# A change to a kernel

A Trainium2 kernel in raw Bass for eight cores. Each change is traced through the code before it is run; then its result is given, and at the end why.

## The inputs

From the reference program:

~~~python
kernel_name = 'mk_adj_resnorm_d1_adj_r2_81babd'
_drawn_inputs = setup_inputs
def setup_inputs(seed: int=0):
    np.random.seed(seed)
    _w = jnp.asarray
    def _rec_inputs():
        import jax
        import jax.numpy as jnp
        _gk = jax.random.key(seed)
        x = -0.000929 + 1 * jax.random.normal(jax.random.fold_in(_gk, 1), (2048, 256), jnp.float32)
        _w = (1.0 + jnp.arange(2048, dtype=jnp.float32)) ** (-0.5)
        _w = _w / _w.mean()
        _pij = jnp.clip(0.0078125 * _w[:, None] * _w[None, :], 0.0, 1.0)
        _a = jax.random.uniform(jax.random.fold_in(_gk, 2), (2048, 2048)) < _pij
        _af = _a.astype(jnp.float32)
        _af = _af * jax.random.uniform(jax.random.fold_in(_gk, 3), (2048, 2048), jnp.float32, 0.05, 5.22011)
        adj = _af
        return (x, adj)
    x, adj = _rec_inputs()
    def _L0_gnn_setup():
        import jax, jax.numpy as jnp
        import numpy as np
        N = 1024
        HID = 256
        H = 8
        key = jax.random.key(seed)
        ks = jax.random.split(key, 8)
        x = jax.random.normal(ks[0], (N, HID), dtype=jnp.float32)
        sp = jax.random.normal(ks[1], (N, N), dtype=jnp.float32)
        zero_mask = jax.random.uniform(ks[2], (N, N)) < 0.2
        spatial_encoding = jnp.where(zero_mask, 0.0, sp)
        edge_encoding = jax.random.normal(ks[3], (N, N), dtype=jnp.float32)
        s = 1.0 / np.sqrt(HID)
        Wq = jax.random.normal(ks[4], (HID, HID * H), dtype=jnp.float32) * s
        Wk = jax.random.normal(ks[5], (HID, HID * H), dtype=jnp.float32) * s
        Wv = jax.random.normal(ks[6], (HID, HID * H), dtype=jnp.float32) * s
        Wout = jax.random.normal(ks[7], (HID * H, HID), dtype=jnp.float32) * (1.0 / np.sqrt(HID * H))
        return {'x': x, 'spatial_encoding': spatial_encoding, 'edge_encoding': edge_encoding, 'Wq': Wq, 'Wk': Wk, 'Wv': Wv, 'Wout': Wout}
    _L0_gnn_all = _L0_gnn_setup()
    _L0_gnn_in = {k: v for k, v in _L0_gnn_all.items() if k in ('Wq', 'Wk', 'Wv', 'Wout')}
    del _L0_gnn_all
    return {'x': x, 'adj': adj, 'L0_gnn_Wq': _L0_gnn_in['Wq'], 'L0_gnn_Wk': _L0_gnn_in['Wk'], 'L0_gnn_Wv': _L0_gnn_in['Wv'], 'L0_gnn_Wout': _L0_gnn_in['Wout']}
def setup_inputs(seed=0):
    import zlib
    import numpy as np
    out = dict(_drawn_inputs(seed))
    spreads = {}
    factors = {}
    for name, (base, spread) in spreads.items():
        noise = np.random.default_rng([zlib.crc32(name.encode()), seed]).standard_normal(out[name].shape)
        drawn = base * np.exp(spread * noise) if base else spread * noise
        out[name] = jnp.asarray(drawn.astype(out[name].dtype))
    for name, factor in factors.items():
        out[name] = (out[name] * factor).astype(out[name].dtype)
    return out
~~~

## The kernel

This version passes the check below. Parts that the changes do not touch are left out, as marked.

~~~python
from contextlib import ExitStack
import concourse.bass as bass
from concourse import mybir
F32 = mybir.dt.float32
F32R = mybir.dt.float32r
ALU = mybir.AluOpType
ACT = mybir.ActivationFunctionType
AX = mybir.AxisListType
CORES = 8
P = 128
BANK = 512
MASKED = -1000000.0
EPS = 1e-5
def build_program(n, d, H):
    nc = bass.Bass("TRN2", target_bir_lowering=False)
    R = n // H
    T = d // P
    ST = R // P
    CP = H // 2
    PAIRS = H // 2
    ITEMS = PAIRS * CP
    WIDE = ST * 2 * R
    HALF_SCALE = 0.5 * float(d) ** -0.5
    assert T == 2 and ST == 2 and 2 * R == BANK and 2 * d == BANK and H == CORES and CP == 4
# ... lines 25 to 28 left out
    wv = dram("wv", [CP, P, T * 2 * d])
# ... lines 30 to 38 left out
    def sem(name):
        return ctx.enter_context(nc.semaphore(name))
    LOGITS = 10
    m_hi, m_lo = sb("m_hi", [P, CP, T, BANK], F32R), sb("m_lo", [P, CP, T, BANK], F32R)
    wv_hi, wv_lo = sb("wv_hi", [P, CP, T, BANK], F32R), sb("wv_lo", [P, CP, T, BANK], F32R)
    bias = sb("bias", [P, CP, WIDE])
    qk_hi, qk_lo = sb("qk_hi", [P, 2, 2, 2, R], F32R), sb("qk_lo", [P, 2, 2, 2, R], F32R)
    z_hi, z_lo = sb("z_hi", [P, 2, 2, 2, R], F32R), sb("z_lo", [P, 2, 2, 2, R], F32R)
    logits = [sb(f"logits{u}", [P, WIDE]) for u in range(LOGITS)]
    p_hi = [sb(f"p_hi{h}", [P, ST, BANK], F32R) for h in range(2)]
    p_lo = [sb(f"p_lo{h}", [P, ST, BANK], F32R) for h in range(2)]
    xa_hi, xa_lo = sb("xa_hi", [P, WIDE], F32R), sb("xa_lo", [P, WIDE], F32R)
    xb_hi, xb_lo = sb("xb_hi", [P, WIDE], F32R), sb("xb_lo", [P, WIDE], F32R)
    staging, wo_raw = sb("staging", [P, WIDE]), sb("wo_raw", [P, T, d])
    wo_hi, wo_lo = sb("wo_hi", [P, T, d], F32R), sb("wo_lo", [P, T, d], F32R)
    acc = sb("acc", [P, ST, d])
    keymax = [sb(f"keymax{h}", [P, BANK]) for h in range(2)]
    maxes = [sb(f"maxes{h}", [P, R]) for h in range(2)]
    rowmax = sb("rowmax", [P, 2, ST])
    p_sum = [sb(f"p_sum{h}", [P, BANK]) for h in range(2)]
    ident, ones = sb("ident", [P, P]), sb("ones", [P, 2])
    keep, rdenom, weight = sb("keep", [P, ST]), sb("rdenom", [P, 2, ST]), sb("weight", [P, 2, ST])
    stats, moments = sb("stats", [P, ST, 6]), sb("moments", [P, ST, 2])
    eps, std, rstd = sb("eps", [P, 1]), sb("std", [P, ST]), sb("rstd", [P, ST])
# ... lines 63 to 68 stand in the diff
    ps = ctx.enter_context(nc.psum_tensor("ps_ring", [P, 5, BANK], F32))
# ... lines 70 to 76 stand in the diff
    wk_hi_ready, wk_lo_ready = sem("wk_hi_ready"), sem("wk_lo_ready")
    filled, evicted = sem("filled"), sem("evicted")
    mk_hi_ready, q_hi_ready, z_hi_ready = sem("mk_hi_ready"), sem("q_hi_ready"), sem("z_hi_ready")
    wv_hi_ready, wv_lo_ready = sem("wv_hi_ready"), sem("wv_lo_ready")
    xt_hi_ready, xt_lo_ready = sem("xt_hi_ready"), sem("xt_lo_ready")
    xn_hi_ready, xn_lo_ready = sem("xn_hi_ready"), sem("xn_lo_ready")
    wo_hi_ready, wo_lo_ready = sem("wo_hi_ready"), sem("wo_lo_ready")
    mask_ready, bias_ready, masks_joined = sem("mask_ready"), sem("bias_ready"), sem("masks_joined")
    keep_ps, keep_ready = sem("keep_ps"), sem("keep_ready")
# ... lines 86 to 92 stand in the diff
        sem("sums_joined"), sem("denom_ps"), sem("rdenom_ready"), sem("weight_ready"))
    y_ps, y_added = sem("y_ps"), sem("y_added")
    stats_ready, moments_ready, std_ready, rstd_ready, normed = (
        sem("stats_ready"), sem("moments_ready"), sem("std_ready"), sem("rstd_ready"), sem("normed"))
    stored = sem("stored")
# ... lines 98 to 103 stand in the diff
    def fill_numbers():
# ... lines 105 to 114 stand in the diff
    FILLS = fill_numbers()
    def fill(kind, i, j=0):
        return FILLS[kind, i, j]
    def bank_of(f, half):
        return sorted((2 * f % 5, (2 * f + 1) % 5))[half]
    def half_of(f, half):
# ... lines 121 to 129 left out
    def in_qk_home(i):
        return i in (ITEMS - 3, ITEMS - 1)
# ... lines 132 to 142 left out
        return (xb_hi, xb_lo) if p else (xa_hi, xa_lo)
    def xt_cut(p, part):
        return xt_of(p)[part][:, :].rearrange("p (t q) -> p t q", t=T)
    def xn_cut(part):
        return (xa_hi, xa_lo)[part][:, :].rearrange("p (h s e) -> p h s e", h=2, s=ST)
    def tile_no(i, h):
# ... lines 149 to 157 stand in the diff
        def load_xt(p):
            sp.dma_start(staging[:, :], x_t[p]).then_inc(xt_in, 16)
# ... lines 160 to 166 stand in the diff
            else:
                sp.wait_ge(wq_lo_ready, 1)
            sp.dma_start(wo_raw[:, :, :], wout[h]).then_inc(wo_in, 16)
        def load_wk(piece):
            c, blocks = wk_pieces[piece]
            sp.dma_start(wk_raw[c][:, blocks], wk_t[c, :, blocks]).then_inc(wk_in[piece], 16)
        def load_adj(c):
            sp.dma_start(bias[:, c, :], adj_t[c]).then_inc(adj_in[c], 16)
# ... lines 175 to 177 left out
        load_xt(0)
        load_wk(3)
        load_wk(4)
        for c in range(CP):
            load_adj(c)
        sp.wait_ge(xt_lo_ready, 1)
# ... lines 184 to 195 stand in the diff
            sp.wait_ge(xn_lo_ready, p)
            if p + 1 < PAIRS:
                load_xt(p + 1)
                if p > 1:
                    load_wo(2 * p - 2)
                    load_wo(2 * p - 1)
                sp.wait_ge(xt_lo_ready, p + 2)
# ... lines 203 to 207 left out
        for s in range(ST):
            sp.wait_ge(normed, s + 1)
            sp.dma_start(out[:, s, :], acc[:, s, :]).then_inc(stored, 16)
        sp.wait_ge(stored, 16 * ST)
    @block.tensor
    def _(pe):
# ... lines 214 to 220 left out
        def stage_m(c):
            f = fill("m", c)
            claim(f, 1)
            for piece, (pair, blocks) in enumerate(wk_pieces):
# ... lines 225 to 239 left out
                pe.wait_ge(wk_lo_ready, piece + 1)
# ... lines 241 to 244 left out
        def stage_q(i, k):
            p, c = divmod(i, CP)
# ... lines 247 to 264 left out
        def stage_s(i, h):
# ... lines 266 to 284 left out
        def stage_z(i, h):
            p = i // CP
            f = fill("z", i, h)
            def x_part(a, s, t):
                return xn_cut(a)[:, h, s, t * P:(t + 1) * P]
            claim(f, 0)
            pe.wait_ge(xn_lo_ready, p + 1)
            pe.wait_ge(p_hi_ready, tile_no(i, h) + 1)
            for at, t in enumerate(halves_of(f)):
                if at:
                    claim(f, 1)
                for a in range(2):
                    for s in range(ST):
                        pe.matmul(half_of(f, t), x_part(a, s, t), p_hi[h][:, s, :], start=a == s == 0, stop=False)
            pe.wait_ge(p_lo_ready, tile_no(i, h) + 1)
            for t in halves_of(f):
                for s in range(ST):
                    done = pe.matmul(half_of(f, t), x_part(0, s, t), p_lo[h][:, s, :], start=False, stop=s == ST - 1)
            done.then_inc(filled, 1)
        def o_product(i, k, t, a, b, e, **kw):
# ... lines 305 to 311 stand in the diff
            elif c == k == 0:
                pe.wait_ge(y_added, 2 * ST * p)
            pe.wait_ge(z_hi_ready, 2 * i + 2)
            for t in range(T):
# ... lines 316 to 326 stand in the diff
            for k in range(2):
                for a in range(2):
                    for e in range(T):
                        o_product(i, k, t, a, 0, e, start=False, stop=False)
            pe.wait_ge(evicted, fill("z", i, 1) + 1)
            for k in range(2):
# ... lines 333 to 335 left out
        def transpose_keymax(p, h):
            pe.wait_ge(max_steps[h], (p + 1) * STEPS)
            if h:
                pe.wait_ge(rowmax_ready, 2 * p + 1)
                if p == 0:
                    pe.wait_ge(maxes_ready, 1)
            elif p:
                pe.wait_ge(maxes_ready, 2 * p)
                if p > 1:
                    pe.wait_ge(rdenom_ready, p - 1)
            else:
                pe.wait_ge(keep_ready, 1)
            for s in range(ST):
                done = pe.transpose(ps_m[:, h * R + s * P:h * R + (s + 1) * P], keymax[h][:, s * P:(s + 1) * P],
                                    ident[:, :])
            done.then_inc(keymax_ps, 1)
        def spread_maxes(p, h):
            pe.wait_ge(rowmax_ready, 2 * p + h + 1)
            for s in range(ST):
                done = pe.transpose(ps_m[:, h * R + s * P:h * R + (s + 1) * P],
                                    rowmax[:, h, s:s + 1].to_broadcast([P, P]), ident[:, :])
            done.then_inc(maxes_ps, 1)
# ... lines 358 to 365 left out
        def sum_probs(p):
            pe.wait_ge(sums_joined, 2 * (p + 1))
            pe.wait_ge(maxes_ready, min(2 * p + 4, H))
            for h in range(2):
                for s in range(ST):
                    at = 2 * (ST * h + s)
                    done = pe.matmul(ps_m[:, at:at + 2], p_sum[h][:, s * P:(s + 1) * P], ones[:, :],
                                     start=True, stop=True)
            done.then_inc(denom_ps, 1)
# ... lines 375 to 386 left out
        def stage_last_y():
            p = LAST
            pe.wait_ge(wo_lo_ready, H)
            pe.wait_ge(evicted, fill("z", ITEMS - 1, 1) + 1)
# ... lines 391 to 407 left out
        stage_q(0, 0)
        stage_m(2)
        stage_q(0, 1)
        stage_m(3)
        for r in range(1, CP + 1):
            stage_q(r, 0)
            if r == CP:
                count_masked()
            stage_s(r - 1, 0)
            stage_q(r, 1)
            stage_s(r - 1, 1)
        transpose_keymax(0, 0)
        stage_s(CP, 0)
        spread_maxes(0, 0)
        stage_s(CP, 1)
# ... lines 423 to 430 stand in the diff
        stage_s(CP + 1, 1)
# ... lines 432 to 438 stand in the diff
                spread_maxes(p - 1, 1)
            stage_o(g - O_LAG, 0)
            if c == 0:
                sum_probs(p - 2)
            stage_q(g, 1)
            stage_o(g - O_LAG, 1)
            stage_s(g, 0)
            if c == 0:
                stage_y(p - 2, 0)
            stage_s(g, 1)
            if c == 0:
                stage_y(p - 2, 1)
            stage_z(g - Z_LAG, 0)
            if c == CP - 1:
                transpose_keymax(p, 0)
            stage_z(g - Z_LAG, 1)
# ... lines 455 to 465 stand in the diff
        for i in range(BY_DVE + 1, ITEMS):
# ... lines 467 to 475 stand in the diff
        def cut_wq():
            act.wait_ge(wq_in, 16)
            act.activation(wq_hi[:, :, :], wq_raw[:, :, :], ACT.Copy).then_inc(wq_hi_ready, 1)
        def cut_wk(piece):
            c, blocks = wk_pieces[piece]
            act.wait_ge(wk_in[piece], 16)
            if c >= 2:
                act.wait_ge(filled, fill("m", c - 2) + 1)
            act.activation(wk_hi[c % 2][:, blocks], wk_raw[c][:, blocks], ACT.Copy).then_inc(wk_hi_ready, 1)
        def cut_m(c):
            act.wait_ge(filled, fill("m", c) + 1)
            for half, banks in parts_of(fill("m", c)):
# ... lines 488 to 495 stand in the diff
            if p > 1:
                act.wait_ge(filled, fill("s", p * CP - 1, 1) + 1)
            act.activation(xt_of(p)[0][:, :], staging[:, :], ACT.Copy).then_inc(xt_hi_ready, 1)
        def cut_xn(p):
            act.wait_ge(xn_in, 16 * (p + 1))
            if p:
                act.wait_ge(filled, fill("z", p * CP - 1, 1) + 1)
            else:
                act.wait_ge(filled, fill("s", CP - 1, 1) + 1)
            act.activation(xa_hi[:, :], staging[:, :], ACT.Copy).then_inc(xn_hi_ready, 1)
        def cut_wo(p, h):
            act.wait_ge(wo_in, 16 * (2 * p + h + 1))
            if h == 0 and p == 0:
                act.wait_ge(filled, fill("m", CP - 1) + 1)
            elif h == 0:
                act.wait_ge(y_ps, 2 * p - 1)
            elif p == LAST:
                act.wait_ge(o_ps, 2 * (ITEMS - 1))
            else:
                act.wait_ge(o_ps, 2 * CP * (p + 1))
                if p == LAST - 1:
                    act.wait_ge(filled, fill("s", ITEMS - 1, 1) + 1)
            act.activation(wo_cut(p, h, 0), wo_raw[:, :, :], ACT.Copy).then_inc(wo_hi_ready, 1)
        def cut_q(i, k):
            f = fill("q", i, k)
            act.wait_ge(filled, f + 1)
            if i >= 2:
                before = {2: 0, 3: 1, 4: 2, 5: 4}.get(i, i - 1)
                act.wait_ge(filled, fill("s", before, 1) + 1)
            for half, banks in parts_of(f):
                done = act.activation(qk_of(i)[0][:, :, half, k, :].rearrange("p h t r -> p t h r"),
                                      ps[:, banks, :].rearrange("p t (h r) -> p t h r", h=2), ACT.Copy)
            done.then_inc(q_hi_ready, 1)
        def copy_maxes(p, h):
            act.wait_ge(maxes_ps, 2 * p + h + 1)
            if p:
# ... lines 532 to 541 stand in the diff
            if i:
                act.wait_ge(filled, fill("z", i - 1, h) + 1)
            act.activation(p_hi[h][:, :, :].rearrange("p s e -> p (s e)"), logits_of(i, h)[:, :],
                           ACT.Copy).then_inc(p_hi_ready, 1)
        def cut_z(i, h):
            f = fill("z", i, h)
            act.wait_ge(filled, f + 1)
            if i > BY_DVE + 1:
                act.wait_ge(o_ps, 2 * (i - 1))
            elif 0 < i <= BY_DVE:
                act.wait_ge(o_ps, 2 * i)
            for half, banks in parts_of(f):
                done = act.activation(z_of(i)[0][:, half, :, h, :],
                                      ps[:, banks, :].rearrange("p t (k r) -> p t k r", k=2), ACT.Copy)
            done.then_inc(z_hi_ready, 1)
        def cut_o(p):
            act.wait_ge(o_ps, 2 * CP * (p + 1))
            if p == LAST - 1:
                act.wait_ge(filled, fill("s", ITEMS - 1, 1) + 1)
            act.activation(o_cut(p, 0).rearrange("p t h r -> p t (h r)"), ps_o[:, :, :],
                           ACT.Copy).then_inc(o_hi_ready, 1)
        def cut_last_o(t):
            act.wait_ge(o_ps, 2 * (ITEMS - 1) + t + 1)
# ... lines 565 to 576 left out
        cut_m(1)
        cut_q(0, 0)
        cut_wk(4)
        cut_m(2)
        cut_q(0, 1)
        cut_m(3)
# ... lines 583 to 648 stand in the diff
            cut_p(i, 0)
            cut_z(i - 1, 1)
            exps(i, 1)
            cut_p(i, 1)
            if i == BY_DVE + 1:
                cut_wo(LAST, 0)
            cut_z(i, 0)
        act.wait_ge(const_steps, 3)
        act.activation(table_warm[:, :], ones[:, :], ACT.Sqrt)
        cut_z(ITEMS - 1, 1)
        cut_wo(LAST, 1)
        for t in range(T):
            cut_last_o(t)
        act.wait_ge(moments_ready, ST)
        act.activation(std[:, :], moments[:, :, 1], ACT.Sqrt, bias=eps[:, :]).then_inc(std_ready, 1)
    @block.gpsimd
# ... lines 665 to 670 stand in the diff
            pool.wait_ge(xn_hi_ready, p + 1)
            pool.tensor_tensor(xa_lo[:, :], staging[:, :], xa_hi[:, :], ALU.subtract).then_inc(xn_lo_ready, 1)
        def cut_wo(p, h):
            pool.wait_ge(wo_hi_ready, 2 * p + h + 1)
            pool.tensor_tensor(wo_cut(p, h, 1), wo_raw[:, :, :], wo_cut(p, h, 0),
                               ALU.subtract).then_inc(wo_lo_ready, 1)
        def cut_wv(c):
# ... lines 678 to 684 stand in the diff
            pool.wait_ge(adj_in[c], 16)
            pool.tensor_scalar(masks[c], bias[:, c, :], 0.0, None, ALU.is_equal).then_inc(mask_ready, 1)
        def join_masks(c):
            pool.wait_ge(mask_ready, c + 1)
            if c == 0:
                pool.tensor_tensor(all_masked[:, :], masks[c][:, 0:BANK], masks[c][:, BANK:WIDE],
                                   ALU.mult).then_inc(masks_joined, 1)
            else:
                for s in range(ST):
                    pool.wait_ge(masks_joined, 2 * c - 1 + s)
                    pool.tensor_tensor(all_masked[:, :], all_masked[:, :], masks[c][:, s * BANK:(s + 1) * BANK],
# ... lines 696 to 701 stand in the diff
        def sum_probs(i, h):
            p, c = divmod(i, CP)
            total, prob = p_sum[h], logits_of(i, h)
            pool.wait_ge(exp_ready, tile_no(i, h) + 1)
            if c == 0:
                if p:
# ... lines 708 to 719 stand in the diff
                           pattern=[[-1, P]], channel_multiplier=1).then_inc(const_steps, 1)
        pool.memset(eps[:, :], EPS)
        pool.memset(ones[:, :], 1.0).then_inc(const_steps, 1)
# ... lines 723 to 736 stand in the diff
        shift(1, 0)
        shift(1, 1)
        sum_probs(1, 0)
        sum_probs(1, 1)
# ... lines 741 to 748 stand in the diff
                cut_wo(p - 1, 0)
# ... lines 750 to 765 stand in the diff
    @block.vector
    def _(dve):
        def cut_wq():
            dve.wait_ge(wq_hi_ready, 1)
            dve.tensor_tensor(wq_lo[:, :, :], wq_raw[:, :, :], wq_hi[:, :, :], ALU.subtract).then_inc(wq_lo_ready, 1)
        def cut_wk(piece):
            c, blocks = wk_pieces[piece]
            dve.wait_ge(wk_hi_ready, piece + 1)
            dve.tensor_tensor(wk_lo[c % 2][:, blocks], wk_raw[c][:, blocks], wk_hi[c % 2][:, blocks],
                              ALU.subtract).then_inc(wk_lo_ready, 1)
# ... lines 776 to 781 left out
        def make_bias(c):
            dve.wait_ge(mask_ready, c + 1)
            dve.scalar_tensor_tensor(bias[:, c, :], masks[c], 0.5 * MASKED, bias[:, c, :],
                                     ALU.mult, ALU.add).then_inc(bias_ready, 1)
# ... lines 786 to 789 left out
        def cut_q(i, k):
            dve.wait_ge(q_hi_ready, 2 * i + k + 1)
            for half, banks in parts_of(fill("q", i, k)):
                hi, lo = (cut[:, :, half, k, :].rearrange("p h t r -> p t h r") for cut in qk_of(i))
                done = dve.tensor_tensor(lo, ps[:, banks, :].rearrange("p t (h r) -> p t h r", h=2), hi, ALU.subtract)
            done.then_inc(evicted, 1)
        def add_bias(i, h):
            c = i % CP
            f = fill("s", i, h)
            dve.wait_ge(filled, f + 1)
# ... lines 800 to 809 stand in the diff
            done.then_inc(evicted, 1)
        def join_maxes(i, h):
            p, c = divmod(i, CP)
            new, key = logits_of(i, h), keymax[h]
            dve.wait_ge(evicted, fill("s", i, h) + 1)
            if c == 0:
                if p:
                    dve.wait_ge(keymax_ps, 2 * (p - 1) + h + 1)
                dve.tensor_tensor(key[:, :], new[:, 0:BANK], new[:, BANK:WIDE], ALU.max).then_inc(max_steps[h], 1)
            else:
                for s in range(ST):
                    dve.wait_ge(max_steps[h], p * STEPS + 2 * c - 1 + s)
                    dve.tensor_tensor(key[:, :], key[:, :], new[:, s * BANK:(s + 1) * BANK],
                                      ALU.max).then_inc(max_steps[h], 1)
            if c == CP - 1:
                dve.wait_ge(max_steps[h], (p + 1) * STEPS - 1)
                dve.tensor_tensor(key[:, 0:R], key[:, 0:R], key[:, R:BANK], ALU.max).then_inc(max_steps[h], 1)
        def reduce_maxes(p, h):
            dve.wait_ge(keymax_ps, 2 * p + h + 1)
            if h:
                dve.wait_ge(maxes_ready, 2 * p + 1)
            dve.tensor_reduce(rowmax[:, h, :], ps_m[:, h * R:(h + 1) * R].rearrange("p (s k) -> p s k", s=ST), AX.X,
                              ALU.max).then_inc(rowmax_ready, 1)
        def shift(i, h):
            dve.wait_ge(maxes_ready, 2 * (i // CP) + h + 1)
            tile = logits_of(i, h)[:, :].rearrange("p (k q) -> p k q", q=R)
            dve.tensor_tensor(tile, tile, maxes[h][:, :].unsqueeze(1).to_broadcast([P, WIDE // R, R]),
                              ALU.subtract).then_inc(last_shifted, 1)
        def cut_p(i, h):
            dve.wait_ge(p_hi_ready, tile_no(i, h) + 1)
            dve.tensor_tensor(p_lo[h][:, :, :].rearrange("p s e -> p (s e)"), logits_of(i, h)[:, :],
                              p_hi[h][:, :, :].rearrange("p s e -> p (s e)"),
                              ALU.subtract).then_inc(p_lo_ready, 1)
        def cut_z(i, h):
            dve.wait_ge(z_hi_ready, 2 * i + h + 1)
            for half, banks in parts_of(fill("z", i, h)):
                hi, lo = (cut[:, half, :, h, :] for cut in z_of(i))
                done = dve.tensor_tensor(lo, ps[:, banks, :].rearrange("p t (k r) -> p t k r", k=2), hi, ALU.subtract)
            done.then_inc(evicted, 1)
        def cut_o(p):
            dve.wait_ge(o_hi_ready, p + 1)
            hi, lo = (o_cut(p, part).rearrange("p t h r -> p t (h r)") for part in range(2))
            dve.tensor_tensor(lo, ps_o[:, :, :], hi, ALU.subtract).then_inc(o_lo_ready, 1)
        def cut_last_o(t):
# ... lines 854 to 863 stand in the diff
            if p:
                dve.wait_ge(weight_ready, p)
            dve.reciprocal(rdenom[:, :, :].rearrange("p h s -> p (h s)"),
                           ps_m[:, 0:4 * ST].rearrange("p (s o) -> p s o", o=2)[:, :, 0]).then_inc(rdenom_ready, 1)
        def make_weights(p):
# ... lines 869 to 873 left out
        def add_head(p, h):
            for s in range(ST):
# ... lines 876 to 881 left out
                dve.scalar_tensor_tensor(acc[:, s, :], ps_o[:, h, s * d:(s + 1) * d], weight[:, h, s:s + 1],
                                         acc[:, s, :], ALU.mult, ALU.add).then_inc(y_added, 1)
        def add_last(s, h):
# ... lines 885 to 888 left out
            dve.scalar_tensor_tensor(acc[:, s, :], ps[:, s, h * d:(h + 1) * d], weight[:, h, s:s + 1],
                                     acc[:, s, :], ALU.mult, ALU.add).then_inc(y_added, 1)
# ... lines 891 to 912 left out
        cut_q(0, 0)
# ... lines 914 to 916 left out
        cut_q(0, 1)
        make_bias(1)
        cut_m(3)
        for r in range(1, CP + 1):
            cut_q(r, 0)
            add_bias(r - 1, 0)
            join_maxes(r - 1, 0)
            if r == 1:
                make_bias(2)
# ... lines 926 to 992 stand in the diff
            cut_p(i, 0)
            shift(i, 1)
            cut_z(i - 1, 1)
            if i == BY_DVE + 1:
                add_head(LAST - 1, 1)
            cut_p(i, 1)
# ... lines 999 to 1004 stand in the diff
        make_weights(LAST)
        for t in range(T):
            cut_last_o(t)
        normalise()
    ctx.close()
    return nc
def kernel(x, adj, L0_gnn_Wq, L0_gnn_Wk, L0_gnn_Wv, L0_gnn_Wout):
    import numpy as np
    from concourse.bass_utils import run_bass_kernel_spmd
    x, adj, wq, wk, wv, wout = (np.asarray(a) for a in (x, adj, L0_gnn_Wq, L0_gnn_Wk, L0_gnn_Wv, L0_gnn_Wout))
    n, d = x.shape
    H = wq.shape[1] // d
    R, T, CP, ST, PAIRS = n // H, d // P, H // 2, n // H // P, H // 2
    lay = np.ascontiguousarray
    shared = {
        "wk_t": lay(wk.reshape(d, CP, 2, T, P).transpose(1, 4, 2, 3, 0)),
        "wv": lay(wv.reshape(T, P, CP, 2 * d).transpose(2, 1, 0, 3).reshape(CP, P, T * 2 * d)),
# ... lines 1022 to 1038 left out
~~~

## The check

Each version is built for the chip and then run in the instruction-level simulator with its race detector on. The run must end, and the outputs must be finite and agree with the reference within bounds. A version can fail by a data race, a semaphore race, a deadlock, NaN or inf, wrong values, a read of memory that it has not written, or a refusal by the build. The simulator fills memory that was never written with NaN and refuses most reads of bytes that still belong to an earlier tile.

## Change 1, to the kernel above

~~~diff
--- before.py
+++ after.py
@@ -63,6 +63,7 @@
     table_warm = sb("table_warm", [P, 2])
     wq_raw, wq_hi, wq_lo = wo_raw, wo_hi, wo_lo
     wk_raw = [raw[:, :].rearrange("p (k t e) -> p k t e", k=2, t=T) for raw in logits[LOGITS - CP:]]
+    wv_raw = logits[LOGITS - CP:]
     wk_hi, wk_lo = ([cut[:, :, :].rearrange("p k (t e) -> p k t e", t=T) for cut in cuts] for cuts in (p_hi, p_lo))
     masks = [wv_lo[:, c, :, :].rearrange("p t e -> p (t e)") for c in range(CP)]
     all_masked = p_sum[1]
@@ -70,7 +71,7 @@
     ps_m = ctx.enter_context(nc.psum_tensor("ps_misc", [P, BANK], F32))
     ps_o = ctx.enter_context(nc.psum_tensor("ps_o", [P, 2, BANK], F32))
     wq_in, wk_in = sem("wq_in"), [sem(f"wk_in{piece}") for piece in range(CP + 1)]
-    adj_in, wv_in = [sem(f"adj_in{c}") for c in range(CP)], sem("wv_in")
+    adj_in, wv_in = [sem(f"adj_in{c}") for c in range(CP)], [sem(f"wv_in{c}") for c in range(CP)]
     xt_in, xn_in, wo_in, res_in = sem("xt_in"), sem("xn_in"), sem("wo_in"), sem("res_in")
     const_steps = sem("const_steps")
     wq_hi_ready, wq_lo_ready = sem("wq_hi_ready"), sem("wq_lo_ready")
@@ -86,7 +87,8 @@
     max_steps = [sem(f"max_steps{h}") for h in range(2)]
     keymax_ps, rowmax_ready, maxes_ps, maxes_ready = (
         sem("keymax_ps"), sem("rowmax_ready"), sem("maxes_ps"), sem("maxes_ready"))
-    shifted, last_shifted, exp_ready, summed = sem("shifted"), sem("last_shifted"), sem("exp_ready"), sem("summed")
+    shifted, last_shifted, exp_ready = sem("shifted"), sem("last_shifted"), sem("exp_ready")
+    summed = [sem(f"summed{h}") for h in range(2)]
     p_hi_ready, p_lo_ready = sem("p_hi_ready"), sem("p_lo_ready")
     o_ps, o_hi_ready, o_lo_ready = sem("o_ps"), sem("o_hi_ready"), sem("o_lo_ready")
     sums_joined, denom_ps, rdenom_ready, weight_ready = (
@@ -98,6 +100,7 @@
     Z_LAG, O_LAG = CP, CP + 1
     LAST = PAIRS - 1
     BY_DVE = ITEMS - CP
+    BY_POOL_TILES = 2 * BY_DVE + 1
     STEPS = 2 * CP
     WARM_UPS = 8
     wk_pieces = [(0, slice(0, 1)), (0, slice(1, 2))] + [(c, slice(0, 2)) for c in range(1, CP)]
@@ -105,10 +108,12 @@
         order = [("m", 0, 0), ("m", 1, 0), ("q", 0, 0), ("m", 2, 0), ("q", 0, 1), ("m", 3, 0)]
         for r in range(1, CP + 1):
             order += [("q", r, 0), ("s", r - 1, 0), ("q", r, 1), ("s", r - 1, 1)]
-        order += [("s", CP, 0), ("s", CP, 1), ("q", CP + 1, 0), ("z", 0, 0), ("q", CP + 1, 1), ("z", 0, 1)]
+        order += [("s", CP, 0), ("s", CP, 1), ("q", CP + 1, 0), ("q", CP + 1, 1), ("z", 0, 0), ("z", 0, 1)]
         order += [("s", CP + 1, 0), ("s", CP + 1, 1), ("z", 1, 0), ("z", 1, 1)]
-        for g in range(CP + 2, ITEMS):
+        for g in range(CP + 2, ITEMS - 1):
             order += [("q", g, 0), ("q", g, 1), ("s", g, 0), ("s", g, 1), ("z", g - Z_LAG, 0), ("z", g - Z_LAG, 1)]
+        g = ITEMS - 1
+        order += [("q", g, 0), ("q", g, 1), ("s", g, 0), ("z", g - Z_LAG, 0), ("z", g - Z_LAG, 1), ("s", g, 1)]
         for i in range(BY_DVE, ITEMS):
             order += [("z", i, 0), ("z", i, 1)]
         return {name: at for at, name in enumerate(order)}
@@ -149,9 +154,12 @@
         return 2 * i + h
     def logits_of(i, h):
         return logits[tile_no(i, h) % LOGITS]
-    def sums_after(i, h):
+    def sums_after(i):
         p, c = divmod(i, CP)
-        return p * 2 * (2 * CP - 1) + (h + 1 if c == 0 else 2 + (c - 1) * 4 + 2 * (h + 1))
+        return p * (2 * CP - 1) + 2 * c + 1
+    def maxes_after(i):
+        p, c = divmod(i, CP)
+        return p * STEPS + 2 * c + (2 if c == CP - 1 else 1)
     block = ctx.enter_context(nc.Block())
     @block.sync
     def _(sp):
@@ -160,7 +168,8 @@
         def load_xn(p):
             sp.dma_start(staging[:, :], x_n[p]).then_inc(xn_in, 16)
         def load_wv(c):
-            sp.dma_start(staging[:, :], wv[c]).then_inc(wv_in, 16)
+            sp.wait_ge(wk_lo_ready, c + 2)
+            sp.dma_start(wv_raw[c][:, :], wv[c]).then_inc(wv_in[c], 16)
         def load_wo(h):
             if h:
                 sp.wait_ge(wo_lo_ready, h)
@@ -184,12 +193,9 @@
         load_xt(1)
         sp.dma_start(acc[:, :, :], x_res).then_inc(res_in, 16)
         load_wo(0)
+        for c in range(CP):
+            load_wv(c)
         sp.wait_ge(xt_lo_ready, 2)
-        load_wv(0)
-        for c in range(1, CP):
-            sp.wait_ge(wv_lo_ready, c)
-            load_wv(c)
-        sp.wait_ge(wv_lo_ready, CP)
         load_xn(0)
         load_wo(1)
         for p in range(1, PAIRS):
@@ -305,7 +311,7 @@
             c = i % CP
             return pe.matmul(ps_o[:, t, :], (wv_hi, wv_lo)[a][:, c, e, k * d + t * P:k * d + (t + 1) * P],
                              z_of(i)[b][:, e, k, :, :], **kw)
-        def stage_o(i, k):
+        def stage_o_high(i, k):
             p, c = divmod(i, CP)
             if p == 0:
                 pe.wait_ge(wv_lo_ready, c + 1)
@@ -316,11 +322,16 @@
                 for a in range(2):
                     for e in range(T):
                         o_product(i, k, t, a, 0, e, start=c == k == a == e == 0, stop=False)
+        def stage_o_low(i, k):
+            c = i % CP
             pe.wait_ge(evicted, fill("z", i, 1) + 1)
             for t in range(T):
                 for e in range(T):
                     done = o_product(i, k, t, 0, 1, e, start=False, stop=c == CP - 1 and k == 1 and e == T - 1)
             done.then_inc(o_ps, 1)
+        def stage_o(i, k):
+            stage_o_high(i, k)
+            stage_o_low(i, k)
         def stage_last_o(t):
             i = ITEMS - 1
             pe.wait_ge(z_hi_ready, 2 * i + 2)
@@ -423,8 +434,8 @@
         transpose_keymax(0, 1)
         stage_q(CP + 1, 0)
         spread_maxes(0, 1)
+        stage_q(CP + 1, 1)
         stage_z(0, 0)
-        stage_q(CP + 1, 1)
         stage_z(0, 1)
         stage_s(CP + 1, 0)
         stage_o(0, 0)
@@ -432,7 +443,7 @@
         stage_o(0, 1)
         stage_z(1, 0)
         stage_z(1, 1)
-        for g in range(CP + 2, ITEMS):
+        for g in range(CP + 2, ITEMS - 1):
             p, c = divmod(g, CP)
             stage_q(g, 0)
             if c == 0:
@@ -455,11 +466,24 @@
             if c == CP - 1:
                 transpose_keymax(p, 1)
                 spread_maxes(p, 0)
-        stage_o(BY_DVE - 1, 0)
+        g, i = ITEMS - 1, BY_DVE - 1
+        stage_q(g, 0)
+        stage_o(i - 1, 0)
+        stage_q(g, 1)
+        stage_o(i - 1, 1)
+        stage_s(g, 0)
+        stage_z(i, 0)
+        transpose_keymax(LAST, 0)
+        stage_z(i, 1)
+        spread_maxes(LAST, 0)
+        stage_s(g, 1)
+        stage_o(i, 0)
+        stage_o_high(i, 1)
+        transpose_keymax(LAST, 1)
+        stage_o_low(i, 1)
         spread_maxes(LAST, 1)
-        stage_o(BY_DVE - 1, 1)
+        stage_z(BY_DVE, 0)
         sum_probs(LAST - 1)
-        stage_z(BY_DVE, 0)
         stage_y(LAST - 1, 0)
         stage_z(BY_DVE, 1)
         stage_y(LAST - 1, 1)
@@ -467,9 +491,9 @@
             for j in range(2):
                 stage_z(i, j)
                 stage_o(i - 1, j)
-        sum_probs(LAST)
         stage_last_o(0)
         stage_last_o(1)
+        sum_probs(LAST)
         stage_last_y()
     @block.scalar
     def _(act):
@@ -488,8 +512,8 @@
                 done = act.activation(m_hi[:, c, half, :], ps[:, banks, :], ACT.Copy, scale=HALF_SCALE)
             done.then_inc(mk_hi_ready, 1)
         def cut_wv(c):
-            act.wait_ge(wv_in, 16 * (c + 1))
-            act.activation(wv_hi[:, c, :, :].rearrange("p t e -> p (t e)"), staging[:, :],
+            act.wait_ge(wv_in[c], 16)
+            act.activation(wv_hi[:, c, :, :].rearrange("p t e -> p (t e)"), wv_raw[c][:, :],
                            ACT.Copy).then_inc(wv_hi_ready, 1)
         def cut_xt(p):
             act.wait_ge(xt_in, 16 * (p + 1))
@@ -532,10 +556,10 @@
                 act.wait_ge(shifted, tile_no(p * CP - 1, h) + 1)
             act.activation(maxes[h][:, :], ps_m[:, h * R:(h + 1) * R], ACT.Copy).then_inc(maxes_ready, 1)
         def exps(i, h):
-            if i < BY_DVE:
+            if tile_no(i, h) < BY_POOL_TILES:
                 act.wait_ge(shifted, tile_no(i, h) + 1)
             else:
-                act.wait_ge(last_shifted, tile_no(i - BY_DVE, h) + 1)
+                act.wait_ge(last_shifted, tile_no(i, h) - BY_POOL_TILES + 1)
             act.activation(logits_of(i, h)[:, :], logits_of(i, h)[:, :], ACT.Exp, scale=2.0).then_inc(exp_ready, 1)
         def cut_p(i, h):
             act.wait_ge(exp_ready, tile_no(i, h) + 1)
@@ -583,66 +607,77 @@
         cut_wo(0, 0)
         for r in range(1, CP + 1):
             cut_q(r, 0)
-            if r == 3:
-                cut_wv(1)
-            if r == 4:
-                cut_wv(3)
-            cut_q(r, 1)
             if r == 1:
                 cut_xt(1)
-            if r == 2:
-                cut_wv(0)
-            if r == 3:
-                cut_wv(2)
+            elif r < CP:
+                cut_wv(2 * (r - 2))
+            cut_q(r, 1)
+            if 1 < r < CP:
+                cut_wv(2 * (r - 2) + 1)
+        copy_maxes(0, 0)
         cut_xn(0)
-        copy_maxes(0, 0)
         exps(0, 0)
         cut_p(0, 0)
         copy_maxes(0, 1)
         cut_q(CP + 1, 0)
-        cut_z(0, 0)
+        cut_q(CP + 1, 1)
         exps(0, 1)
         cut_p(0, 1)
-        cut_q(CP + 1, 1)
+        cut_z(0, 0)
         exps(1, 0)
         cut_p(1, 0)
         cut_z(0, 1)
         exps(1, 1)
         cut_p(1, 1)
         cut_z(1, 0)
-        cut_z(1, 1)
-        for g in range(CP + 2, ITEMS):
+        for g in range(CP + 2, ITEMS - 1):
             p, c = divmod(g, CP)
             i = g - Z_LAG
             if c == 0:
+                copy_maxes(p - 1, 0)
+            cut_z(i - 1, 1)
+            if c == 0:
+                cut_q(g, 0)
+                copy_maxes(p - 1, 1)
+                exps(i, 0)
+                cut_p(i, 0)
+                exps(i, 1)
+                cut_p(i, 1)
+                cut_q(g, 1)
                 cut_xn(p - 1)
-            cut_q(g, 0)
-            if c == 0:
-                copy_maxes(p - 1, 1)
-            if c == 1 and p > 1:
-                cut_wo(p - 1, 0)
-            exps(i, 0)
-            cut_p(i, 0)
-            cut_q(g, 1)
-            exps(i, 1)
-            cut_p(i, 1)
-            if c == 0:
                 cut_o(p - 2)
                 cut_wo(p - 2, 1)
-            if c == CP - 1 and p < LAST:
+            else:
+                if c == 1 and p > 1:
+                    cut_wo(p - 1, 0)
+                exps(i, 0)
+                cut_p(i, 0)
+                cut_q(g, 0)
+                exps(i, 1)
+                cut_p(i, 1)
+                cut_q(g, 1)
+            if c == CP - 1:
                 cut_xt(p + 1)
             cut_z(i, 0)
-            if c == CP - 1:
-                copy_maxes(p, 0)
-            cut_z(i, 1)
+        g, i = ITEMS - 1, BY_DVE - 1
+        cut_z(i - 1, 1)
+        exps(i, 0)
+        cut_p(i, 0)
+        cut_q(g, 0)
+        exps(i, 1)
+        cut_p(i, 1)
+        cut_q(g, 1)
+        cut_z(i, 0)
+        copy_maxes(LAST, 0)
+        cut_z(i, 1)
         cut_xn(LAST)
         exps(BY_DVE, 0)
         cut_p(BY_DVE, 0)
         copy_maxes(LAST, 1)
+        cut_o(LAST - 1)
+        cut_wo(LAST - 1, 1)
         exps(BY_DVE, 1)
         cut_p(BY_DVE, 1)
-        cut_o(LAST - 1)
-        cut_wo(LAST - 1, 1)
         cut_z(BY_DVE, 0)
         for i in range(BY_DVE + 1, ITEMS):
             exps(i, 0)
@@ -665,6 +700,8 @@
     def _(pool):
         def cut_xt(p):
             pool.wait_ge(xt_hi_ready, p + 1)
+            if p > 1:
+                pool.wait_ge(max_steps[1], maxes_after(p * CP - 1))
             pool.tensor_tensor(xt_of(p)[1][:, :], staging[:, :], xt_of(p)[0][:, :],
                                ALU.subtract).then_inc(xt_lo_ready, 1)
         def cut_xn(p):
@@ -678,7 +715,7 @@
             pool.wait_ge(masks_joined, 2 * CP - 1)
             pool.wait_ge(bias_ready, c + 1)
             pool.wait_ge(wv_hi_ready, c + 1)
-            pool.tensor_tensor(wv_lo[:, c, :, :].rearrange("p t e -> p (t e)"), staging[:, :],
+            pool.tensor_tensor(wv_lo[:, c, :, :].rearrange("p t e -> p (t e)"), wv_raw[c][:, :],
                                wv_hi[:, c, :, :].rearrange("p t e -> p (t e)"),
                                ALU.subtract).then_inc(wv_lo_ready, 1)
         def make_mask(c):
@@ -696,6 +733,8 @@
                                        ALU.mult).then_inc(masks_joined, 1)
         def shift(i, h):
             pool.wait_ge(maxes_ready, 2 * (i // CP) + h + 1)
+            if h == 0 and i % CP:
+                pool.wait_ge(max_steps[1], maxes_after(i + Z_LAG - 1))
             tile = logits_of(i, h)[:, :].rearrange("p (k q) -> p k q", q=R)
             pool.tensor_tensor(tile, tile, maxes[h][:, :].unsqueeze(1).to_broadcast([P, WIDE // R, R]),
                                ALU.subtract).then_inc(shifted, 1)
@@ -708,12 +747,12 @@
                     pool.wait_ge(denom_ps, p)
                 else:
                     pool.wait_ge(keep_ps, 1)
-                pool.tensor_tensor(total[:, :], prob[:, 0:BANK], prob[:, BANK:WIDE], ALU.add).then_inc(summed, 1)
+                pool.tensor_tensor(total[:, :], prob[:, 0:BANK], prob[:, BANK:WIDE], ALU.add).then_inc(summed[h], 1)
             else:
-                pool.wait_ge(summed, sums_after(i - 1, h))
-                pool.tensor_tensor(total[:, :], total[:, :], prob[:, 0:BANK], ALU.add).then_inc(summed, 1)
-                pool.wait_ge(summed, sums_after(i, h) - 1)
-                pool.tensor_tensor(total[:, :], total[:, :], prob[:, BANK:WIDE], ALU.add).then_inc(summed, 1)
+                pool.wait_ge(summed[h], sums_after(i - 1))
+                pool.tensor_tensor(total[:, :], total[:, :], prob[:, 0:BANK], ALU.add).then_inc(summed[h], 1)
+                pool.wait_ge(summed[h], sums_after(i) - 1)
+                pool.tensor_tensor(total[:, :], total[:, :], prob[:, BANK:WIDE], ALU.add).then_inc(summed[h], 1)
         pool.memset(ident[:, :], 0.0).then_inc(const_steps, 1)
         pool.wait_ge(const_steps, 1)
         pool.affine_select(out=ident[:, :], in_=ident[:, :], compare_op=ALU.not_equal, fill=1.0, base=0,
@@ -723,14 +762,14 @@
         cut_xt(0)
         for c in range(CP):
             make_mask(c)
-        for c in range(CP):
-            join_masks(c)
         cut_wo(0, 0)
         cut_xt(1)
         for c in range(CP):
+            join_masks(c)
+        for c in range(CP):
             cut_wv(c)
+        shift(0, 0)
         cut_xn(0)
-        shift(0, 0)
         shift(0, 1)
         sum_probs(0, 0)
         sum_probs(0, 1)
@@ -741,8 +780,6 @@
         for g in range(CP + 2, ITEMS):
             p, c = divmod(g, CP)
             i = g - Z_LAG
-            if c == 0:
-                cut_xn(p - 1)
             shift(i, 0)
             shift(i, 1)
             if c == 1 and p > 1:
@@ -750,16 +787,17 @@
             sum_probs(i, 0)
             sum_probs(i, 1)
             if c == 0:
+                cut_xn(p - 1)
                 cut_wo(p - 2, 1)
             if c == CP - 1 and p < LAST:
                 cut_xt(p + 1)
+        shift(BY_DVE, 0)
         cut_xn(LAST)
         sum_probs(BY_DVE, 0)
+        cut_wo(LAST - 1, 1)
         sum_probs(BY_DVE, 1)
-        cut_wo(LAST - 1, 1)
         for i in range(BY_DVE + 1, ITEMS):
             sum_probs(i, 0)
-            sum_probs(i, 1)
             if i == BY_DVE + 1:
                 cut_wo(LAST, 0)
         cut_wo(LAST, 1)
@@ -800,10 +838,10 @@
             dve.wait_ge(bias_ready, c + 1)
             old = tile_no(i, h) - LOGITS
             if old >= 0:
-                dve.wait_ge(summed, sums_after(*divmod(old, 2)))
+                dve.wait_ge(summed[h], sums_after(old // 2))
                 dve.wait_ge(p_lo_ready, old + 1)
             elif old >= -CP:
-                dve.wait_ge(wk_lo_ready, CP + 1)
+                dve.wait_ge(wv_lo_ready, old + CP + 1)
             new, offset = (raw.rearrange("p (s q) -> p s q", s=ST) for raw in (logits_of(i, h)[:, :], bias[:, c, :]))
             for half, banks in parts_of(f):
                 done = dve.tensor_tensor(new[:, half, :], ps[:, banks, :], offset[:, half, :], ALU.add)
@@ -854,10 +892,17 @@
             dve.wait_ge(o_hi_ready, LAST + t + 1)
             hi, lo = (o_cut(LAST, part)[:, t, :, :].rearrange("p h r -> p (h r)") for part in range(2))
             dve.tensor_tensor(lo, ps_o[:, t, :], hi, ALU.subtract).then_inc(o_lo_ready, 1)
+        def sum_probs(i, h):
+            total, prob = p_sum[h], logits_of(i, h)
+            dve.wait_ge(exp_ready, tile_no(i, h) + 1)
+            dve.wait_ge(summed[h], sums_after(i - 1))
+            dve.tensor_tensor(total[:, :], total[:, :], prob[:, 0:BANK], ALU.add).then_inc(summed[h], 1)
+            dve.wait_ge(summed[h], sums_after(i) - 1)
+            dve.tensor_tensor(total[:, :], total[:, :], prob[:, BANK:WIDE], ALU.add).then_inc(summed[h], 1)
         def join_sums(p):
             for h in range(2):
                 total = p_sum[h]
-                dve.wait_ge(summed, sums_after(CP * p + CP - 1, h))
+                dve.wait_ge(summed[h], sums_after(CP * p + CP - 1))
                 dve.tensor_tensor(total[:, 0:R], total[:, 0:R], total[:, R:BANK], ALU.add).then_inc(sums_joined, 1)
         def invert_sums(p):
             dve.wait_ge(denom_ps, p + 1)
@@ -926,67 +971,83 @@
             if r == CP:
                 make_keep()
             cut_q(r, 1)
+            add_bias(r - 1, 1)
             if r == CP:
                 reduce_maxes(0, 0)
-            add_bias(r - 1, 1)
             join_maxes(r - 1, 1)
             if r == 1:
                 make_bias(3)
         add_bias(CP, 0)
+        reduce_maxes(0, 1)
+        add_bias(CP, 1)
+        cut_p(0, 0)
+        cut_q(CP + 1, 0)
+        cut_q(CP + 1, 1)
+        cut_p(0, 1)
+        cut_z(0, 0)
         join_maxes(CP, 0)
-        add_bias(CP, 1)
-        reduce_maxes(0, 1)
-        cut_p(0, 0)
-        join_maxes(CP, 1)
-        cut_q(CP + 1, 0)
-        cut_z(0, 0)
-        cut_p(0, 1)
-        cut_q(CP + 1, 1)
         cut_p(1, 0)
         cut_z(0, 1)
+        join_maxes(CP, 1)
+        cut_p(1, 1)
         add_bias(CP + 1, 0)
         join_maxes(CP + 1, 0)
-        cut_p(1, 1)
         add_bias(CP + 1, 1)
         join_maxes(CP + 1, 1)
         cut_z(1, 0)
-        cut_z(1, 1)
-        for g in range(CP + 2, ITEMS):
+        for g in range(CP + 2, ITEMS - 1):
             p, c = divmod(g, CP)
             i = g - Z_LAG
             if c == 0:
-                join_sums(p - 2)
+                reduce_maxes(p - 1, 1)
+            cut_z(i - 1, 1)
             cut_q(g, 0)
-            cut_p(i, 0)
             if c == 0:
                 invert_sums(p - 2)
                 make_weights(p - 2)
             cut_q(g, 1)
+            cut_p(i, 0)
+            if c == 0:
+                cut_o(p - 2)
             cut_p(i, 1)
-            if c == 0:
-                cut_o(p - 2)
+            if c == CP - 1:
+                join_sums(p - 1)
             add_bias(g, 0)
-            join_maxes(g, 0)
-            add_bias(g, 1)
-            join_maxes(g, 1)
-            if c == 0:
+            if c:
+                join_maxes(g, 0)
+                add_bias(g, 1)
+                join_maxes(g, 1)
+            else:
+                add_bias(g, 1)
                 add_head(p - 2, 0)
+                join_maxes(g, 0)
                 add_head(p - 2, 1)
+                join_maxes(g, 1)
             if c == CP - 1:
                 reduce_maxes(p, 0)
             cut_z(i, 0)
-            if c == CP - 1:
-                reduce_maxes(p, 1)
-            cut_z(i, 1)
-        shift(BY_DVE, 0)
+        g, i = ITEMS - 1, BY_DVE - 1
+        cut_z(i - 1, 1)
+        cut_q(g, 0)
+        cut_q(g, 1)
+        cut_p(i, 0)
+        cut_p(i, 1)
         join_sums(LAST - 1)
+        add_bias(g, 0)
+        join_maxes(g, 0)
+        reduce_maxes(LAST, 0)
+        cut_z(i, 0)
+        cut_z(i, 1)
+        add_bias(g, 1)
+        join_maxes(g, 1)
+        reduce_maxes(LAST, 1)
         cut_p(BY_DVE, 0)
         shift(BY_DVE, 1)
+        cut_o(LAST - 1)
+        shift(BY_DVE + 1, 0)
         invert_sums(LAST - 1)
         make_weights(LAST - 1)
         cut_p(BY_DVE, 1)
-        cut_o(LAST - 1)
-        shift(BY_DVE + 1, 0)
         cut_z(BY_DVE, 0)
         add_head(LAST - 1, 0)
         for i in range(BY_DVE + 1, ITEMS):
@@ -999,6 +1060,7 @@
             if i + 1 < ITEMS:
                 shift(i + 1, 0)
             cut_z(i, 0)
+            sum_probs(i, 1)
         cut_z(ITEMS - 1, 1)
         join_sums(LAST)
         invert_sums(LAST)
~~~

### Trace

1. The hunks in order.
   - `wv_raw` names the last four logits tiles (6 to 9), which `wk_raw` also uses.
   - `wv_in` becomes four semaphores and `summed` becomes two. `BY_POOL_TILES = 25` is new.
   - `fill_numbers` moves z(0,0) behind q(5,1) and z(11,*) before s(15,1).
   - `sums_after` loses `h`; `maxes_after` is new.
   - SP's `load_wv` targets `wv_raw[c]` behind `wk_lo_ready`, and its calls move.
   - `stage_o` splits into high and low. The PE order changes at the start and the tail.
   - ACT: `cut_wv` reads `wv_raw`, `exps` uses the tile threshold, and the order changes.
   - Pool: `cut_xt` and `shift` gain waits on `max_steps[1]`; the `sum_probs` waits and the order change; the last items' h=1 sums leave.
   - DVE: `add_bias` waits change, `sum_probs` is added, and the order changes.

2. `wv_raw` bytes. `wk_raw[c]` and `wv_raw[c]` are both logits[6+c]. Piece c+1 is the last piece of block c (pieces 0 and 1 for c=0, piece 4 for c=3). `sp.wait_ge(wk_lo_ready, c + 2)` counts that piece's subtraction, which itself waited on the ACT copy. Both readers of the old bytes are therefore finished before the DMA. For tile 6, `add_bias` has old=-4 and waits `wv_lo_ready, old + CP + 1` = 1; for tile 9 it waits 4. Pool's subtraction of that same block gives the count, so the overwrite is closed.

3. Could that wait stall start-up? `add_bias(3,0)` needs `wv_lo_ready` 1. Pool `cut_wv(0)` needs `masks_joined` 7, `bias_ready` 1 and `wv_hi_ready` 1. ACT runs `cut_wv(0)` at r=2 and DVE runs `make_bias(3)` at r=1. Before that, Pool needs `cut_wo(0,0)`, fed by ACT's `cut_wo` ahead of its loop, and `cut_xt(1)`, fed by ACT at r=1. All of these come before the need, so nothing circular appears here.

4. Fill order. PE issues s(4,0), s(4,1), q(5,0), q(5,1), z(0,0), z(0,1), s(5,0), s(5,1), z(1,0), z(1,1). The new list is the same. DVE evicts s(4,0), s(4,1), q(5,0), q(5,1), z(0,0), z(0,1), s(5,0), s(5,1), z(1,0), and then z(1,1) first in the g=6 trip. At the tail both engines run q(15,0), q(15,1), s(15,0), z(11,0), z(11,1), s(15,1). `filled` and `evicted` keep their numbering.

5. `maxes_after` values. `join_maxes` adds 1 for c=0, 2 for each later c, and 1 more for c=3, so a pair adds 1+2+2+2+1 = 8 = STEPS. `maxes_after(4)`: p=1, c=0, gives 8+1 = 9. `maxes_after(14)`: 24+4+1 = 29. Both agree with the increments.

6. Does the new wait in Pool's `shift` always have its producer earlier? The line is `if h == 0 and i % CP: pool.wait_ge(max_steps[1], maxes_after(i + Z_LAG - 1))`. For i=11 it asks for `join_maxes(14,1)`, which DVE issues in trip g=14, ahead of `cut_p(11,0)` in the g=15 tail. For i=9 it asks for 25, `join_maxes(12,1)` in trip g=12, ahead of `cut_p(9,0)` in trip g=13. The steady state holds.

7. The first trip is i=1, called straight after `sum_probs(0, 1)` as `shift(1, 0)`. Here i % 4 = 1, so it waits for `max_steps[1]` ≥ `maxes_after(4)` = 9. Pair 0 leaves the count at 8. The ninth increment can come only from `join_maxes(4,1)`.

8. The new DVE sequence around it reads: `cut_p(0, 0)`, `cut_q(CP + 1, 0)`, `cut_q(CP + 1, 1)`, `cut_p(0, 1)`, `cut_z(0, 0)`, `join_maxes(CP, 0)`, `cut_p(1, 0)`, `cut_z(0, 1)`, `join_maxes(CP, 1)`. So `cut_p(1,0)` stands before `join_maxes(4,1)` in one instruction stream. In the version before the diff, `join_maxes(CP, 1)` stood ahead of `cut_p(1, 0)`.

9. What does DVE's `cut_p(1,0)` need? `dve.wait_ge(p_hi_ready, tile_no(i, h) + 1)` with tile 2 is 3. `p_hi_ready` is incremented only by ACT's `cut_p`, in the order (0,0), (0,1), (1,0), so 3 needs ACT `cut_p(1,0)`. That waits `exp_ready` 3, which follows `exps(1,0)`. Tile 2 is below 25, so `exps` takes the branch `act.wait_ge(shifted, 3)`.

10. `shifted` is incremented only by Pool's `shift`: (0,0), (0,1), then (1,0). The value 3 needs `shift(1,0)`, the instruction held in step 7. The ring is closed:
    - Pool `shift(1,0)` waits for DVE `join_maxes(4,1)`.
    - DVE is held at `cut_p(1,0)`, waiting for ACT.
    - ACT is held at `exps(1,0)`, waiting for Pool.

11. Can anything break the ring? `last_shifted` is not consulted for tile 2. `max_steps[1]` has no other producer than `join_maxes` with h=1, and its pair 0 total is exactly 8. The h=0 steps go to `max_steps[0]`. Each engine's waits hold up the instructions after them in its own stream; the Trainium skill's architecture page gives every engine its own instruction stream and program counter, synchronized only by semaphores. No schedule avoids the ring.

12. Do the engines reach this point? DVE's earlier entries need `cut_p(0,0)` and `cut_p(0,1)`, fed by `shift(0,0)` and `shift(0,1)`. Those have i % 4 = 0 and take no new wait. `cut_z(0,0)` needs ACT's z copy, which comes after ACT's `cut_p(0,1)` and before `exps(1,0)`. `join_maxes(4,0)` needs `keymax_ps` 1 and the eviction of s(4,0), both given. Pool passes `cut_xn(0)` (staging is loaded after `xt_lo_ready` 2) and the first sums. So the ring is met on the way in.

13. Remaining places, briefly. The `exps` threshold of 25 matches `shift(BY_DVE, 0)` on Pool, and DVE starts at tile 25. DVE's `sum_probs(i, 1)` on items 13 to 15 has per-h waits that match `sums_after`. `transpose_keymax(LAST, 0)` waits `rdenom_ready` 2, given in trip g=12. No earlier fault shows in the printed lines.

14. Weighing: the one fault found is certain on every schedule and is met just after the first tile pair. Three engines wait on one another, PE and SP stall behind them, and the run should not end. The forecast is a deadlock.

Verdict before the run: it deadlocks (chance of passing: 3 in 100).

### Result

The version deadlocked.

~~~text
DeadlockException: Deadlock detected!
simulate(): machine quiescent with 5 timeline(s) still parked — deadlock:
  Core 0: ACT waits for PL, PL waits for DVE, DVE waits for ACT.
  Core 0: ACT is stuck at I-2523 (EventSemaphore, just before kernel.py:563): shifted (Sem147) is 2 and must be >= 3. PL I-2974 (TensorTensor, kernel.py:739) would add 1, but comes 1 instruction after I-2973, where PL is stuck; 22 more instructions would add to it.
  Core 0: PL is stuck at I-2973 (EventSemaphore, just before kernel.py:739): max_steps1 (Sem142) is 8 and must be >= 9. DVE I-3330 (TensorTensor, kernel.py:856) would add 1, but comes 7 instructions after I-3323, where DVE is stuck; 23 more instructions would add to it.
  Core 0: DVE is stuck at I-3323 (EventSemaphore, just before kernel.py:878): p_hi_ready (Sem152) is 2 and must be >= 3. ACT I-2527 (Activation, kernel.py:568) would add 1, but comes 4 instructions after I-2523, where ACT is stuck; 29 more instructions would add to it.
  Core 0: SP is stuck at I-75 (EventSemaphore, just before kernel.py:169): xt_lo_ready (Sem131) is 2 and must be >= 3. PL I-3019 (TensorTensor, kernel.py:705) would add 1, but comes 46 instructions after I-2973, where PL is stuck; 1 more instruction would add to it.
  Core 0: PE is stuck at I-624 (EventSemaphore, just before kernel.py:312): z_hi_ready (Sem127) is 1 and must be >= 2. ACT I-2530 (Activation, kernel.py:578) would add 1, but comes 7 instructions after I-2523, where ACT is stuck; 30 more instructions would add to it.
~~~

## Trying a fix

Steps 7 to 10 found this fault: DVE's `cut_p(1, 0)` needs `p_hi_ready` 3, ACT needs `shifted` 3, and Pool's new wait needs `max_steps1` 9, given only by `join_maxes(CP, 1)` behind that cut. The patch moves this join ahead of the cut and keeps Pool's wait.

~~~diff
--- before.py
+++ after.py
@@ -987,7 +987,7 @@
         cut_z(0, 0)
         join_maxes(CP, 0)
+        join_maxes(CP, 1)
         cut_p(1, 0)
         cut_z(0, 1)
-        join_maxes(CP, 1)
         cut_p(1, 1)
         add_bias(CP + 1, 0)
~~~

The moved join needs s(4,1), evicted earlier in the DVE stream, and `keymax_ps` 2, which PE gives before q(5,0). Neither needs `shift(1,0)`, so the ninth step arrives and the ring opens. The later waits on `max_steps[1]` have their producers ahead of the dependent cuts. The remaining risk is a race or a second stall in the large reordering that this early deadlock hid, especially at left-out lines. Chance of passing: 86 in 100.

The patched version passed the check.

The run confirms that with `join_maxes(CP, 1)` ahead of `cut_p(1, 0)` the program ends with right outputs; the patched version was not run on a chip. The patch cures the fault and keeps every Pool wait. It gives up this one call's later place on DVE, where `cut_p(1, 0)` and `cut_z(0, 1)` now follow the join. Pool's new wait in `shift` is the other place to mend. No hunk was tested alone.

## Why change 1 failed

The rule, from code and message, is that a wait cannot be met by an increment that stands behind its own consequence. Before the change Pool's `shift` waited for `maxes_ready` alone, and DVE joined item 4's maxima ahead of `cut_p(1, 0)`. A chip would hang too (not run): the Trainium skill's page on debugging hangs names an unsatisfiable set of semaphore waits as a cause.

The trace in hindsight. Steps 7 to 10 decided it and hold. Step 12's question, whether the engines get that far, is settled by the counts in the message. The later waits of step 6 and the places in step 13 lie past the stop in the failing run; the patched version keeps those lines and ended. No deciding step rested on left-out lines.

To carry over. When a change adds a semaphore wait indexed by loop trip or reorders the producing engine, compute the wait for the peeled trips too, and check that nothing before the producing call in its own stream depends on the waiter.
